# A change to a kernel

A Trainium2 kernel in raw Bass. Each change is traced through the code before it is run; then its result is given, and at the end why.

## The inputs

The reference program's inputs, by name, type and shape:

~~~text
x: float32 [1250, 768]
src: int32 [21250]
dst: int32 [21250]
edge_type_3: int32 [21250]
node_type_3: int32 [1250]
L0_gnn_node_emb: float32 [3, 128]
L0_gnn_w_rel1: float32 [3, 896, 896]
L0_gnn_w_root1: float32 [896, 896]
L0_gnn_b1: float32 [896]
L0_gnn_w_rel2: float32 [3, 896, 768]
L0_gnn_w_root2: float32 [896, 768]
L0_gnn_b2: float32 [768]
L0_gnn_w_rel3: float32 [3, 768, 768]
L0_gnn_w_root3: float32 [768, 768]
L0_gnn_b3: float32 [768]
~~~

## The kernel

This version passes the check below. Parts that the changes do not touch are left out, as marked.

~~~python
from contextlib import ExitStack
import concourse.bass as bass
from concourse import mybir
P = 128
N = 1250
E = 21250
NREL = 3
DX = 768
DT = 128
NTYPE = 3
D1 = DX + DT
EPS = 1e-5
TK = 125
NT = N // TK
NB = 3
BW = 418
NP = NB * BW
CH = 128
NCH = -(-E // CH) + 1
WIN = 28
NW = -(-N // WIN)
NWP = NW * WIN
DW = NREL * WIN
TH = NT // 2
HW = TH * DW
ONEHOTS = 4
MINV = 3
BANK = 512
K = [DX // P, D1 // P, DX // P]
KROOT = [K[0] + 1, K[1], K[2]]
OC = [D1 // P, DX // P, DX // P]
NL = 3
KMAX = 7
HALVES = 2
PIECES = (NREL + 1) * HALVES
WSLOTS = 4
KH = 4
F32 = mybir.dt.float32
F32R = mybir.dt.float32r
F16 = mybir.dt.float16
I32 = mybir.dt.int32
ALU = mybir.AluOpType
ACT = mybir.ActivationFunctionType
AX = mybir.AxisListType
def piece_chunks(layer, p):
    r, half = divmod(p, HALVES)
    k = KROOT[layer] if r == NREL else K[layer]
    mid = -(-k // 2)
    return (0, mid) if half == 0 else (mid, k)
def agg_base(layer, b):
    return sum(NB * NREL * K[x] for x in range(layer)) + b * NREL * K[layer]
def root_base(layer, b):
    return sum(NB * K[x] for x in range(layer)) + b * K[layer]
def out_base(layer, b):
    return sum(NB * OC[x] for x in range(layer)) + b * OC[layer]
def prep_base(layer):
    return sum(K[x] for x in range(layer))
def c_load_index(layer, b, r):
    return (layer * NB + b) * NREL + r
def c_slot(b, r):
    return (b * NREL + r) % 2
def c_loads_of_slot(layer, b, r):
    per_layer = [sum(c_slot(x, y) == s for x in range(NB) for y in range(NREL)) for s in range(2)]
    s = c_slot(b, r)
    return layer * per_layer[s] + sum(
        c_slot(x, y) == s for x in range(NB) for y in range(NREL) if (x, y) <= (b, r)
    )
def piece_dmas(layer, p):
    return 2 if layer == 0 and p == PIECES - 1 else 1
def w_loaded_value(layer, b, p):
    s = p % WSLOTS
    per = [16 * sum(piece_dmas(x, q) for q in range(s, PIECES, WSLOTS)) for x in range(NL)]
    before = sum(NB * OC[x] * per[x] for x in range(layer)) + b * OC[layer] * per[layer]
    within = 16 * sum(piece_dmas(layer, q) for q in range(s, p + 1, WSLOTS))
    return before + within, per[layer]
def build(nc, xT, x, src_cols, key_dst_cols, type_cols, dst_rows, node_cols, node_row, embT,
          w_emb, weights, biasT, out):
    with ExitStack() as ctx:
        def sb(name, shape, dt, stack=ctx):
            return stack.enter_context(nc.sbuf_tensor(name, shape, dt))
        def sem(name):
            return ctx.enter_context(nc.semaphore(name))
        def dram(name, shape, dt):
            return nc.dram_tensor(name, shape, dt).ap()
        counts_dram = dram("counts_dram", (NB, NREL, TK, NT, BW), F16)
        ew_dram = dram("ew_dram", (OC[0], P, P), F32)
        h_dram = [dram(f"h{layer + 1}T_dram", (OC[layer], P, NP), F32) for layer in range(NL)]
        hin = [xT, h_dram[0], h_dram[1]]
        hp = sb("h_parts", [P, 2, NT, KMAX * P], F16)
        cbuf = sb("count_slots", [P, 2, NT, BW], F16)
        invc = sb("inv_count", [P, NREL, NP], F32)
        ident = sb("ident", [P, P], F32)
        bias = sb("bias", [P, sum(OC)], F32)
        unscale = sb("unscale", [P, NL, KMAX], F32)
        scale = sb("scale", [P, 1], F32)
# ... lines 96 to 101 left out
        type_node = sb("type_node", [P, NT, 32], F16)
        type_row = sb("type_row", [P, NP], F16)
        ones16 = sb("ones16", [P, P], F16)
        xbufs = [cbuf[:, s].rearrange("p t n -> p (t n)").bitcast(F32)[:, 0:NP] for s in (1, 0)]
        bctx = ExitStack()
        csb = sb("counts", [P, NT, NREL, NWP], F16, bctx)
        row1h = sb("row_onehot", [P, ONEHOTS, TK], F16, bctx)
        col1h = sb("col_onehot", [P, ONEHOTS, NT * DW], F16, bctx)
        iota_row = sb("iota_row", [P, TK], F16, bctx)
        iota_col = sb("iota_col", [P, NT * DW], F16, bctx)
        win_no = sb("win_no", [P, NW], F32, bctx)
        e_int = sb("e_int", [P, 3, NCH], I32, bctx)
        e_tile = sb("e_tile", [P, NCH], F32, bctx)
        e_row = sb("e_row", [P, NCH], F32, bctx)
        e_win = sb("e_win", [P, NCH], F32, bctx)
        e_col = sb("e_col", [P, NCH], F32, bctx)
        win_col = sb("win_col", [P, 2, NCH], F32, bctx)
        HC = NCH // 2
# ... lines 120 to 129 left out
        before = sb("before", [NW, NW], F32, bctx)
# ... lines 131 to 136 left out
        emb_sb = sb("emb_sb", [P, 32], F32, bctx)
        wemb_sb = sb("wemb_sb", [P, NREL + 1, D1], F32, bctx)
        ew_sb = sb("ew_sb", [P, D1], F32, bctx)
        bctx.close()
        gt = sb("g_parts", [P, (NREL + 1) * KMAX, 2, BW], F32R)
        wraw = sb("w_raw", [P, WSLOTS, KH * P], F32)
        wp = sb("w_parts", [P, WSLOTS, 2, KH * P], F32R)
        gtmp = sb("g_tmp", [P, 2, BW], F32)
# ... lines 145 to 150 left out
        LX, LY, LSLOT = 0, DX, 2 * DX
        def ln_part(t, at, width):
            return ln[0:TK, bass.ds((t & 1) * LSLOT + DX + at, width)]
        ps = ctx.enter_context(nc.psum_tensor("ps", [P, 8, BANK], F32))
        psf = ps[:, :, :].rearrange("p b n -> p (b n)")
# ... lines 156 to 162 left out
        edge_cols = sem("edge_cols")
        limits = sem("limits")
        lim_mm = sem("lim_mm")
        ranges = sem("ranges")
        range_mm = sem("range_mm")
        table = sem("table")
        row_made = sem("row_made")
        win_cols = sem("win_cols")
        col_made = sem("col_made")
        onehot_used = sem("onehot_used")
        window_mm = sem("window_mm")
        window_out = sem("window_out")
        counts_stored = sem("counts_stored")
        degree_mm = sem("degree_mm")
        inv_steps = sem("inv_steps")
        types_made = sem("types_made")
        type_row_made = sem("type_row_made")
        ew_mm = sem("ew_mm")
        ew_out = sem("ew_out")
        ew_stored = sem("ew_stored")
        x_first_loaded = [sem(f"x_first_loaded{s}") for s in range(2)]
        x_loaded = sem("x_loaded")
        scale_steps = sem("scale_steps")
        x_scaled = sem("x_scaled")
        turned = sem("turned")
        hp_hi = sem("hp_hi")
        hp_lo = sem("hp_lo")
        c_loaded = [sem(f"c_loaded{s}") for s in range(2)]
# ... lines 191 to 213 left out
        out_stored = sem("out_stored")
        FREE2 = 2
        LN_STEPS = 4
        def visits_of(eng, w):
            return (eng.value_load(visits[0:1, bass.ds(w, 1)], min_val=0, max_val=NCH - MINV),
                    eng.value_load(visits[0:1, bass.ds(w + NW, 1)], min_val=MINV, max_val=NCH),
                    eng.value_load(visits[0:1, bass.ds(w + 2 * NW, 1)], min_val=0,
                                   max_val=NW * NCH))
        def chunk_of(first, i):
            return (first + i).with_bounds(min_val=0, max_val=NCH - 1)
        def wait_build_done(eng):
            eng.wait_ge(counts_stored, 16 * NREL * NB)
            eng.wait_ge(ew_stored, 16)
            eng.wait_ge(types_made, 1 + NT)
            eng.wait_ge(type_row_made, 1)
        def wait_counts_used(eng, layer, b, r):
            eng.wait_ge(agg_mm, agg_base(layer, b) + (r + 1) * K[layer])
            if layer == 0:
                eng.wait_ge(emb_mm, b * NREL + r + 1)
        NLN0 = OC[2]
        block = ctx.enter_context(nc.Block())
        @block.sync
        def _(sp):
            for c in range(2):
                sp.dma_start(xbufs[c], xT[c]).then_inc(x_first_loaded[c], 16)
            sp.dma_start(e_int[:, 0, :], src_cols).then_inc(edges_in, 16)
            sp.dma_start(e_int[:, 1, :], key_dst_cols).then_inc(edges_in, 16)
            sp.dma_start(e_int[:, 2, :], type_cols).then_inc(edges_in, 16)
            sp.dma_start(dst_int[:, :, :], dst_rows).then_inc(rows_in, 16)
            sp.dma_start(node_int[0:TK, :], node_cols).then_inc(types_in, 16)
            sp.dma_start(row_int[96:128, :], node_row.partition_broadcast(32)).then_inc(types_in, 16)
            sp.dma_start(wemb_sb[:, :, :], w_emb).then_inc(emb_in, 16)
            sp.wait_ge(zeroed, 1)
            sp.dma_start(emb_sb[:, 0:NTYPE], embT).then_inc(emb_in, 16)
            sp.dma_start(bias[:, :], biasT).then_inc(bias_in, 16)
            for b in range(NB):
                last = min(-(-(b + 1) * BW // WIN), NW)
                sp.wait_ge(window_out, FREE2 + last)
                for r in range(NREL):
                    sp.dma_start(counts_dram[b, r], csb[0:TK, :, r, b * BW:(b + 1) * BW])\
                      .then_inc(counts_stored, 16)
            for c in range(2, K[0]):
                sp.wait_ge(turned, c - 1)
                sp.dma_start(xbufs[c % 2], xT[c]).then_inc(x_first_loaded[c % 2], 16)
            def load_counts(layer, b, r):
                sp.dma_start(cbuf[0:TK, c_slot(b, r)], counts_dram[b, r])\
                  .then_inc(c_loaded[c_slot(b, r)], 16)
            def load_piece(layer, b, p, c):
                q = (out_base(layer, b) + c) * PIECES + p
                sp.wait_ge(w_lo, q + 1)
                k0, k1 = piece_chunks(layer, p)
                r = p // HALVES
                kx = min(k1, K[layer])
                sp.dma_start(wraw[:, p % WSLOTS, 0:(kx - k0) * P],
                             weights[layer][bass.ds(c, 1), r, :, k0 * P:kx * P]
                             .rearrange("a p n -> (a p) n"))\
                  .then_inc(w_loaded[p % WSLOTS], 16)
                if k1 > kx:
                    sp.dma_start(wraw[:, p % WSLOTS, (kx - k0) * P:(k1 - k0) * P],
                                 ew_dram[bass.ds(c, 1)].rearrange("a p n -> (a p) n"))\
                      .then_inc(w_loaded[p % WSLOTS], 16)
            for layer in range(NL):
                for b in range(NB):
                    if layer == 0 and b == 0:
                        sp.wait_ge(counts_stored, 16 * NREL * NB)
                        sp.wait_ge(turned, K[0])
                        load_counts(layer, b, 0)
                        wait_build_done(sp)
                    for p in range(WSLOTS):
                        load_piece(layer, b, p, 0)
                    if b == 0:
                        sp.wait_ge(turned, prep_base(layer + 1))
                        load_counts(layer, b, 1)
                    wait_counts_used(sp, layer, b, 0)
                    load_counts(layer, b, 2)
                    n0 = root_base(layer, b)
                    if layer:
                        sp.wait_ge(h_stored, 16 * (out_base(layer - 1, b) + OC[layer - 1]) + 16)
                    for k in range(K[layer]):
                        sp.wait_ge(root_lo, n0 + k + 1)
# ... lines 294 to 313 left out
        def _(pool):
            pool.sem_inc(g_lo, FREE2)
            pool.sem_inc(root_lo, FREE2)
            pool.iota(iota_row[:, :], [[1, TK]], base=0, channel_multiplier=0,
                      allow_small_or_imprecise_dtypes=True).then_inc(const_made, 1)
            pool.iota(iota_col[:, :], [[1, NT * DW]], base=1, channel_multiplier=0,
                      allow_small_or_imprecise_dtypes=True).then_inc(const_made, 1)
            pool.iota(win_no[:, :], [[1, NW]], base=0, channel_multiplier=0,
                      allow_small_or_imprecise_dtypes=True).then_inc(const_made, 1)
            pool.iota(w_start[:, 0:1], [[0, 1]], base=0, channel_multiplier=WIN,
                      allow_small_or_imprecise_dtypes=True).then_inc(const_made, 1)
            pool.iota(w_start[:, 1:2], [[0, 1]], base=WIN - 1, channel_multiplier=WIN,
                      allow_small_or_imprecise_dtypes=True).then_inc(const_made, 1)
            pool.iota(ch_up[:, :], [[1, NCH]], base=1, channel_multiplier=0,
                      allow_small_or_imprecise_dtypes=True).then_inc(const_made, 1)
            pool.iota(ch_down[:, :], [[-1, NCH]], base=NCH, channel_multiplier=0,
                      allow_small_or_imprecise_dtypes=True).then_inc(const_made, 1)
            pool.iota(iota_t[:, :], [[1, 32]], base=0, channel_multiplier=0,
                      allow_small_or_imprecise_dtypes=True).then_inc(const_made, 1)
            pool.iota(row_id[:, :], [[0, 1]], base=-96, channel_multiplier=1,
                      allow_small_or_imprecise_dtypes=True).then_inc(const_made, 1)
            pool.memset(ones32[:, :], 1.0).then_inc(const_made, 1)
            pool.memset(ones16[:, :], 1.0).then_inc(const_made, 1)
            pool.memset(eps[:, :], EPS).then_inc(const_made, 1)
            pool.memset(emb_sb[:, :], 0.0).then_inc(zeroed, 1)
            pool.wait_ge(const_made, 10)
            pool.affine_select(out=ident[:, :], in_=ones32[:, :], pattern=[[-1, P]], base=0,
# ... lines 341 to 345 left out
            def load_x(layer, c):
                n = prep_base(layer) - K[0] + c
                if n:
                    pool.wait_ge(x_loaded, n * 16)
                pool.dma_start(xbufs[0], hin[layer][c])\
                    .then_inc(x_loaded, 16)
            pool.wait_ge(types_in, 32)
            pool.tensor_copy(node_f[0:TK, :], node_int[0:TK, :]).then_inc(types_made, 1)
            pool.wait_ge(types_made, 1)
            for t in range(NT):
                pool.tensor_scalar(type_node[0:TK, t, :], iota_t[0:TK, :], node_f[0:TK, t:t + 1],
                                   None, ALU.is_equal).then_inc(types_made, 1)
            def low(layer, base, idx, tmp, at, hi_sem, hi_value, lo_sem):
                pool.wait_ge(hi_sem, hi_value)
                pool.tensor_tensor(gt[:, bass.ds(at, 1), 1, :].rearrange("p a n -> p (a n)"), tmp,
                                   gt[:, bass.ds(at, 1), 0, :].rearrange("p a n -> p (a n)")
                                   .bitcast(F32), ALU.subtract).then_inc(lo_sem, 1)
            for layer in range(NL):
                kk = K[layer]
# ... lines 365 to 387 left out
            def load_ln(t):
                if t:
                    pool.wait_ge(ln_turned, t)
                    pool.wait_ge(ln_loaded, t * 32)
                pool.dma_start(ln_z.rearrange("p (c n) -> p c n", c=OC[2]),
                               h_dram[2][:, :, bass.ds(t * TK, TK)].rearrange("c p n -> p c n"))\
                    .then_inc(ln_loaded, 16)
                pool.wait_ge(ln_done, t + 1)
                pool.dma_start(ln_part(t, LX, DX), x[bass.ds(t * TK, TK), :])\
                    .then_inc(ln_loaded, 16)
# ... lines 398 to 404 left out
        def _(act):
# ... lines 406 to 408 left out
            act.sem_inc(h_stored, 16)
            def scale_x(n, xbuf=xbufs[0]):
                act.wait_ge(scale_steps, 4 * (n + 1))
                act.activation(xbuf[:, 0:N], xbuf[:, 0:N], ACT.Copy, scale=scale[:, 0:1])\
                   .then_inc(x_scaled, 1)
            def high_x(n, c):
                act.wait_ge(turned, n + 1)
                act.activation(hp[0:TK, 0, :, bass.ds(c * P, P)],
                               psf[0:TK, 4 * BANK:4 * BANK + NT * P]
                               .rearrange("p (t d) -> p t d", t=NT), ACT.Copy).then_inc(hp_hi, 1)
            with act.Fori(0, NW) as w:
                act.wait_ge(window_mm, w + 1)
                s = w & 1
                win = bass.ds(w * WIN, WIN)
                for half in range(2):
                    last = act.activation(csb[0:TK, half * TH:(half + 1) * TH, :, win],
                                          psf[0:TK, bass.ds(s * (2 * BANK) + half * BANK, HW)]
                                          .rearrange("p (t r j) -> p t r j", t=TH, r=NREL), ACT.Copy)
                last.then_inc(window_out, 1)
            for c in range(K[0]):
                scale_x(c, xbufs[c % 2])
                high_x(c, c)
            act.wait_ge(ew_mm, 1)
            act.activation(ew_sb[:, :].rearrange("p (a n) -> p a n", a=2),
                           ps[:, 0:2, 0:D1 // 2], ACT.Copy).then_inc(ew_out, 1)
            act.wait_ge(ew_out, 1)
            act.dma_start(ew_dram.rearrange("c p j -> p c j"),
                          ew_sb[:, :].rearrange("p (c j) -> p c j", c=OC[0])).then_inc(ew_stored, 16)
            act.wait_ge(bias_in, 16)
            def g_high(at, tmp, ready, value, done):
                act.wait_ge(ready, value)
                act.activation(gt[:, bass.ds(at, 1), 0, :].rearrange("p a n -> p (a n)"), tmp,
                               ACT.Copy).then_inc(done, 1)
            def w_high(layer, b, p, c):
                first, per = w_loaded_value(layer, b, p)
                act.wait_ge(w_loaded[p % WSLOTS], c * per + first)
                q = (out_base(layer, b) + c) * PIECES + p
                act.wait_ge(w_used, q + 1)
                k0, k1 = piece_chunks(layer, p)
                act.activation(wp[:, p % WSLOTS, 0, 0:(k1 - k0) * P],
                               wraw[:, p % WSLOTS, 0:(k1 - k0) * P], ACT.Copy).then_inc(w_hi, 1)
            def relu_out(layer, b, c):
                n = out_base(layer, b) + c
# ... lines 452 to 459 left out
            def ln_std_of(t):
                act.wait_ge(ln_var, t + 2)
                act.activation(std[0:TK, 0:1], mean_var[0:TK, 1:2], ACT.Sqrt,
                               bias=eps[0:TK, 0:1]).then_inc(ln_std, 1)
            def store_ln(t):
                act.wait_ge(ln_done, FREE2 + t + 1)
                act.wait_ge(out_stored, 16 * t + 16)
                act.dma_start(out[bass.ds(t * TK, TK), :], ln_part(t, LY, DX)).then_inc(out_stored, 16)
            wait_build_done(act)
            for layer in range(NL):
                kk = K[layer]
                for b in range(NB):
                    n0, m0 = agg_base(layer, b), root_base(layer, b)
                    def agg_high(r, k):
                        n = n0 + r * kk + k
                        g_high(k + r * kk, gtmp[:, bass.ds(n & 1, 1), :].rearrange("p a n -> p (a n)"),
                               agg_mean, FREE2 + n + 1, g_hi)
                    if b == 0 and layer:
                        last = K[layer] - 1
                        agg_high(0, 0)
                        agg_high(0, 1)
# ... lines 481 to 528 left out
            act.wait_ge(out_stored, 16 * NT + 16)
            act.wait_ge(h_stored, 16 * (out_base(NL - 1, NB - 1) + OC[NL - 1]) + 16)
        @block.vector
        def _(dve):
            dve.sem_inc(agg_mean, FREE2)
            dve.sem_inc(w_lo, WSLOTS)
            dve.sem_inc(ln_done, FREE2)
            dve.sem_inc(ln_var, 1)
            def scale_of(layer, n, c, xbuf=xbufs[0]):
                if layer:
                    dve.wait_ge(x_loaded, (n - K[0] + 1) * 16)
                else:
                    dve.wait_ge(x_first_loaded[c % 2], (c // 2 + 1) * 16)
                dve.tensor_reduce(hmax[:, :], xbuf[:, 0:N], AX.X, ALU.max,
                                  apply_absolute_value=True).then_inc(scale_steps, 1)
                dve.wait_ge(scale_steps, 4 * n + 1)
                dve.tensor_scalar(hexp[:, :], hmax[:, :].bitcast(I32), 0xFF << 23, None,
                                  ALU.bitwise_and).then_inc(scale_steps, 1)
                dve.wait_ge(scale_steps, 4 * n + 2)
                u = unscale[:, layer, bass.ds(c, 1)].bitcast(I32)
                dve.tensor_scalar(u, hexp[:, :], float(14 << 23), float(13 << 23), ALU.max,
                                  ALU.subtract).then_inc(scale_steps, 1)
                dve.wait_ge(scale_steps, 4 * n + 3)
                dve.tensor_scalar(scale[:, :].bitcast(I32), u, -1.0, float(254 << 23), ALU.mult,
                                  ALU.add).then_inc(scale_steps, 1)
            def low_x(n, c):
                dve.wait_ge(hp_hi, n + 1)
                dve.tensor_tensor(hp[0:TK, 1, :, bass.ds(c * P, P)],
                                  psf[0:TK, 4 * BANK:4 * BANK + NT * P]
                                  .rearrange("p (t d) -> p t d", t=NT),
                                  hp[0:TK, 0, :, bass.ds(c * P, P)], ALU.subtract).then_inc(hp_lo, 1)
            dve.wait_ge(edges_in, 48)
            step = 0
            def quotient(out, a, by):
                nonlocal step
                dve.tensor_scalar(out, a, 1.0 / by, 0.5 / by - 0.5, ALU.mult, ALU.add)\
                   .then_inc(edge_cols, 1)
                dve.wait_ge(edge_cols, step + 1)
                dve.tensor_scalar(out, out, 1.5 * 2**23, 1.5 * 2**23, ALU.add, ALU.subtract)\
                   .then_inc(edge_cols, 1)
                dve.wait_ge(edge_cols, step + 2)
                step += 2
            def add_scaled(out, a, by, b):
                nonlocal step
                dve.scalar_tensor_tensor(out, a, float(by), b, ALU.mult, ALU.add)\
                   .then_inc(edge_cols, 1)
                dve.wait_ge(edge_cols, step + 1)
                step += 1
            quotient(e_tile[:, :], e_int[:, 0, :], TK)
            add_scaled(e_row[:, :], e_tile[:, :], -TK, e_int[:, 0, :])
            quotient(e_win[:, :], e_int[:, 1, :], WIN)
            add_scaled(e_col[:, :], e_win[:, :], -WIN, e_int[:, 1, :])
            add_scaled(e_col[:, :], e_int[:, 2, :], WIN, e_col[:, :])
            add_scaled(e_col[:, :], e_tile[:, :], DW, e_col[:, :])
            dve.tensor_scalar(e_col[:, :], e_col[:, :], 1.0, None, ALU.add).then_inc(edge_cols, 1)
            step += 1
            dve.wait_ge(rows_in, 16)
            dve.tensor_reduce(dst_lim[:, 0:2], dst_int[:, :, :], AX.X, ALU.min).then_inc(limits, 1)
            dve.tensor_reduce(dst_lim[:, 2:4], dst_int[:, :, :], AX.X, ALU.max).then_inc(limits, 1)
            dve.wait_ge(limits, 2)
# ... lines 589 to 610 left out
            dve.wait_ge(ranges, 9)
            dve.tensor_tensor(ends[:, 3:4], ends[:, 0:1], ends[:, 1:2], ALU.subtract).then_inc(ranges, 1)
            dve.tensor_scalar(ends[:, 2:3], ends[:, 1:2], float(NCH - MINV), None, ALU.min)\
               .then_inc(ranges, 1)
            dve.wait_ge(ranges, 11)
            dve.tensor_scalar(ends[:, 3:4], ends[:, 3:4], float(MINV), None, ALU.max).then_inc(ranges, 1)
            dve.wait_ge(range_mm, 1)
            dve.tensor_copy(visits[:, :], ps[0:1, 1, 0:3 * NW]).then_inc(table, 1)
            dve.wait_ge(table, 1)
            def window_cols(w):
                dve.scalar_tensor_tensor(win_col[:, bass.ds(w & 1, 1), :].rearrange("p a n -> p (a n)"),
                                         e_win[:, :], win_no[:, bass.ds(w, 1)], e_col[:, :],
                                         ALU.is_equal, ALU.mult).then_inc(win_cols, 1)
            def onehots(w, v, chunk, first):
                slot = bass.ds(v & (ONEHOTS - 1), 1)
                dve.wait_ge(onehot_used, v + 1)
                dve.tensor_scalar(row1h[:, slot, :].rearrange("p a n -> p (a n)"), iota_row[:, :],
                                  e_row[:, bass.ds(chunk, 1)], None, ALU.is_equal)\
                   .then_inc(row_made, 1)
                if first:
                    dve.wait_ge(win_cols, w + 1)
                dve.tensor_scalar(col1h[:, slot, :].rearrange("p a n -> p (a n)"), iota_col[:, :],
                                  win_col[:, bass.ds(w & 1, 1), bass.ds(chunk, 1)]
                                  .rearrange("p a n -> p (a n)"), None, ALU.is_equal)\
                   .then_inc(col_made, 1)
            with dve.Fori(0, NW) as w:
                first, n, v0 = visits_of(dve, w)
                window_cols(w)
                onehots(w, v0, first, True)
                with dve.Fori(1, n) as i:
                    onehots(w, v0 + i, chunk_of(first, i), False)
            for c in range(K[0]):
                scale_of(0, c, c, xbufs[c % 2])
                low_x(c, c)
            dve.memset(type_row[96:128, N:NP], 0.0)
            dve.wait_ge(types_in, 32)
            dve.tensor_scalar(type_row[96:128, 0:N], row_int[96:128, :], row_id[96:128, 0:1], None,
                              ALU.is_equal).then_inc(type_row_made, 1)
            wait_build_done(dve)
            def w_low(layer, b, p, c):
                q = (out_base(layer, b) + c) * PIECES + p
                dve.wait_ge(w_hi, q + 1)
                k0, k1 = piece_chunks(layer, p)
                n = (k1 - k0) * P
                dve.tensor_tensor(wp[:, p % WSLOTS, 1, 0:n], wraw[:, p % WSLOTS, 0:n],
                                  wp[:, p % WSLOTS, 0, 0:n].bitcast(F32), ALU.subtract)\
                   .then_inc(w_lo, 1)
# ... lines 658 to 674 left out
            for layer in range(NL):
                kk = K[layer]
                for b in range(NB):
                    n0 = agg_base(layer, b)
                    cols = slice(b * BW, (b + 1) * BW)
                    def inverse_counts(r):
                        if layer:
                            return
                        n = (b * NREL + r) * 3
                        degree = ps[:, 2, 0:BW]
                        dve.wait_ge(degree_mm, b * NREL + r + 1)
                        dve.tensor_scalar(cmax[:, :], degree, 1.0, None, ALU.max)\
                           .then_inc(inv_steps, 1)
                        dve.wait_ge(inv_steps, n + 1)
                        dve.reciprocal(cmax[:, :], cmax[:, :]).then_inc(inv_steps, 1)
                        dve.wait_ge(inv_steps, n + 2)
                        dve.scalar_tensor_tensor(invc[:, r, cols], degree, 0.0, cmax[:, :],
                                                 ALU.is_gt, ALU.mult).then_inc(inv_steps, 1)
                        dve.wait_ge(inv_steps, n + 3)
                    def mean(r, k):
                        n = n0 + r * kk + k
                        dve.wait_ge(agg_mm, n + 1)
                        dve.wait_ge(g_lo, n + 1)
                        dve.scalar_tensor_tensor(
                            gtmp[:, bass.ds(n & 1, 1), :].rearrange("p a n -> p (a n)"),
                            psf[:, bass.ds((n & 1) * BANK, BW)],
                            unscale[:, layer, bass.ds(k, 1)],
                            invc[:, r, cols], ALU.mult, ALU.mult).then_inc(agg_mean, 1)
                    if b == 0 and layer:
                        last = kk - 1
                        n1 = prep_base(layer)
                        mean(0, 0)
# ... lines 707 to 762 left out
        def _(pe):
            pe.sem_inc(onehot_used, ONEHOTS)
            pe.sem_inc(w_used, WSLOTS)
            def turn_x(n, xbuf=xbufs[0]):
                pe.wait_ge(x_scaled, n + 1)
                if not (isinstance(n, int) and n == 0):
                    pe.wait_ge(hp_lo, n)
                for t in range(NT):
                    last = pe.transpose(psf[0:TK, 4 * BANK + t * P:4 * BANK + (t + 1) * P],
                                        xbuf[:, t * TK:(t + 1) * TK], ident[:, :])
                last.then_inc(turned, 1)
            pe.wait_ge(const_made, 14)
            pe.wait_ge(limits, 6)
# ... lines 776 to 781 left out
            pe.matmul(ps[0:1, 1, NW:2 * NW], ends[:, 3:4], ident[0:NW, 0:NW], start=True, stop=True)
            pe.matmul(ps[0:1, 1, 2 * NW:3 * NW], ends[:, 3:4], before[:, :], start=True, stop=True)\
              .then_inc(range_mm, 1)
            pe.wait_ge(table, 1)
            def visit(w, v, first, last):
                pe.wait_ge(row_made, v + 1)
                pe.wait_ge(col_made, v + 1)
                slot = bass.ds(v & (ONEHOTS - 1), 1)
                rows = row1h[:, slot, :].rearrange("p a n -> p (a n)")
                for half in range(2):
                    m = pe.matmul(psf[0:TK, bass.ds((w & 1) * (2 * BANK) + half * BANK, HW)], rows,
                                  col1h[:, slot, half * HW:(half + 1) * HW]
                                  .rearrange("p a n -> p (a n)"), start=first, stop=last)
                return m
            with pe.Fori(0, NW) as w:
                _, n, v0 = visits_of(pe, w)
                pe.wait_ge(window_out, w + 1)
                visit(w, v0, True, False).then_inc(onehot_used, 1)
                with pe.Fori(1, n - 1) as i:
                    visit(w, v0 + i, False, False).then_inc(onehot_used, 1)
                visit(w, v0 + n - 1, False, True).then_inc(onehot_used, 1)
                pe.matmul(ps[0:1, 7, 0:1], ones16[:, 0:1], ones16[:, 0:1], start=True, stop=True)\
                  .then_inc(window_mm, 1)
            for c in range(K[0]):
                turn_x(c, xbufs[c % 2])
            pe.wait_ge(emb_in, 32)
            pe.wait_ge(window_out, FREE2 + NW)
            for r in range(NREL + 1):
                for j in range(2):
                    last = pe.matmul(ps[32 * r:32 * r + 32, j, 0:D1 // 2], emb_sb[:, :],
                                     wemb_sb[:, r, j * (D1 // 2):(j + 1) * (D1 // 2)],
                                     start=True, stop=True)
            last.then_inc(ew_mm, 1)
            pe.wait_ge(ew_out, 1)
            def degrees(b, r):
                if b or r:
                    pe.wait_ge(inv_steps, 3 * (b * NREL + r))
                pe.wait_ge(out_relu, FREE2 + out_base(0, b))
                for t in range(NT):
                    last = pe.matmul(ps[:, 2, 0:BW], ones16[0:TK, :], cbuf[0:TK, c_slot(b, r), t, :],
                                     start=(t == 0), stop=(t == NT - 1))
                last.then_inc(degree_mm, 1)
            def aggregate(layer, b, r, k):
                n = agg_base(layer, b) + r * K[layer] + k
                pe.wait_ge(agg_mean, n + 1)
                pe.wait_ge(hp_lo, prep_base(layer) + k + 1)
                for part in range(2):
                    for t in range(NT):
                        last = pe.matmul(psf[:, bass.ds((n & 1) * BANK, BW)],
                                         hp[0:TK, part, t, bass.ds(k * P, P)],
                                         cbuf[0:TK, c_slot(b, r), t, :],
                                         start=(part == 0 and t == 0), stop=(part == 1 and t == NT - 1))
                last.then_inc(agg_mm, 1)
                return last
# ... lines 836 to 859 left out
            def turn_ln(t):
                pe.wait_ge(ln_loaded, t * 32 + 32)
                pe.wait_ge(ln_var, t + 1)
                for c in range(OC[2]):
                    last = pe.transpose(psf[0:TK, 4 * BANK + c * P:4 * BANK + (c + 1) * P],
                                        ln_z[:, c * TK:(c + 1) * TK], ident[:, :])
                last.then_inc(ln_turned, 1)
            for layer in range(NL):
                for b in range(NB):
                    for r in range(NREL):
                        pe.wait_ge(c_loaded[c_slot(b, r)], 16 * c_loads_of_slot(layer, b, r))
                        if layer == 0:
                            degrees(b, r)
                        if b == 0 and r == 0 and layer:
                            for k in range(3):
                                aggregate(layer, b, r, k)
                            turn_x(prep_base(layer) + K[layer] - 1)
# ... lines 877 to 906 left out
def kernel(x, src, dst, edge_type_3, node_type_3, L0_gnn_node_emb, L0_gnn_w_rel1, L0_gnn_w_root1,
# ... lines 908 to 916 left out
    def by_column(a):
        return a.reshape(NCH, CH).T
    def tiled(w_rel, w_root, k):
        w = np.concatenate([np.asarray(w_rel), np.asarray(w_root)[None]])[:, :k * P]
        oc = w.shape[2] // P
        return w.reshape(NREL + 1, k, P, oc, P).transpose(3, 0, 2, 1, 4).reshape(oc, NREL + 1, P, k * P)
# ... lines 923 to 943 left out
    t = {name: nc.dram_tensor(name, a.shape, mybir.dt.from_np(a.dtype), kind="ExternalInput").ap()
         for name, a in arrays.items()}
    out = nc.dram_tensor("out", (N, DX), F32, kind="ExternalOutput").ap()
# ... lines 947 to 952 left out
~~~

## The check

Each version is built for the chip and then run in the instruction-level simulator with its race detector on. The run must end, and the outputs must be finite and agree with the reference within bounds. A version can fail by a data race, a semaphore race, a deadlock, NaN or inf, wrong values, a read of memory that it has not written, or a refusal by the build. The simulator fills memory that was never written with NaN and refuses most reads of bytes that still belong to an earlier tile.

## Change 1, to the kernel above

~~~diff
--- before.py
+++ after.py
@@ -24,7 +24,10 @@
 TH = NT // 2
 HW = TH * DW
 ONEHOTS = 4
-MINV = 3
+HEAD = 3
+MINV = HEAD + 2
+RG_BITS = 5
+RG = 1 << RG_BITS
 BANK = 512
 K = [DX // P, D1 // P, DX // P]
 KROOT = [K[0] + 1, K[1], K[2]]
@@ -86,7 +89,6 @@
         ew_dram = dram("ew_dram", (OC[0], P, P), F32)
         h_dram = [dram(f"h{layer + 1}T_dram", (OC[layer], P, NP), F32) for layer in range(NL)]
         hin = [xT, h_dram[0], h_dram[1]]
-        hp = sb("h_parts", [P, 2, NT, KMAX * P], F16)
         cbuf = sb("count_slots", [P, 2, NT, BW], F16)
         invc = sb("inv_count", [P, NREL, NP], F32)
         ident = sb("ident", [P, P], F32)
@@ -102,14 +104,15 @@
         type_node = sb("type_node", [P, NT, 32], F16)
         type_row = sb("type_row", [P, NP], F16)
         ones16 = sb("ones16", [P, P], F16)
-        xbufs = [cbuf[:, s].rearrange("p t n -> p (t n)").bitcast(F32)[:, 0:NP] for s in (1, 0)]
+        xbuf1 = sb("x_chunk", [P, NP], F32)
+        xbufs = [cbuf[:, 1].rearrange("p t n -> p (t n)").bitcast(F32)[:, 0:NP], xbuf1[:, :]]
         bctx = ExitStack()
+        row1h = sb("row_onehot", [P, NCH, TK], F16, bctx)
         csb = sb("counts", [P, NT, NREL, NWP], F16, bctx)
-        row1h = sb("row_onehot", [P, ONEHOTS, TK], F16, bctx)
         col1h = sb("col_onehot", [P, ONEHOTS, NT * DW], F16, bctx)
         iota_row = sb("iota_row", [P, TK], F16, bctx)
         iota_col = sb("iota_col", [P, NT * DW], F16, bctx)
-        win_no = sb("win_no", [P, NW], F32, bctx)
+        win_no = sb("win_no", [P, NW + 1], F32, bctx)
         e_int = sb("e_int", [P, 3, NCH], I32, bctx)
         e_tile = sb("e_tile", [P, NCH], F32, bctx)
         e_row = sb("e_row", [P, NCH], F32, bctx)
@@ -138,6 +141,7 @@
         wemb_sb = sb("wemb_sb", [P, NREL + 1, D1], F32, bctx)
         ew_sb = sb("ew_sb", [P, D1], F32, bctx)
         bctx.close()
+        hp = sb("h_parts", [P, 2, NT, KMAX * P], F16)
         gt = sb("g_parts", [P, (NREL + 1) * KMAX, 2, BW], F32R)
         wraw = sb("w_raw", [P, WSLOTS, KH * P], F32)
         wp = sb("w_parts", [P, WSLOTS, 2, KH * P], F32R)
@@ -166,13 +170,14 @@
         ranges = sem("ranges")
         range_mm = sem("range_mm")
         table = sem("table")
-        row_made = sem("row_made")
+        row_diff = sem("row_diff")
+        row_steps = sem("row_steps")
         win_cols = sem("win_cols")
         col_made = sem("col_made")
         onehot_used = sem("onehot_used")
         window_mm = sem("window_mm")
         window_out = sem("window_out")
-        counts_stored = sem("counts_stored")
+        counts_stored = [sem(f"counts_stored{b}") for b in range(NB)]
         degree_mm = sem("degree_mm")
         inv_steps = sem("inv_steps")
         types_made = sem("types_made")
@@ -214,6 +219,7 @@
         out_stored = sem("out_stored")
         FREE2 = 2
         LN_STEPS = 4
+        E_ROW_STEPS = 3
         def visits_of(eng, w):
             return (eng.value_load(visits[0:1, bass.ds(w, 1)], min_val=0, max_val=NCH - MINV),
                     eng.value_load(visits[0:1, bass.ds(w + NW, 1)], min_val=MINV, max_val=NCH),
@@ -222,7 +228,8 @@
         def chunk_of(first, i):
             return (first + i).with_bounds(min_val=0, max_val=NCH - 1)
         def wait_build_done(eng):
-            eng.wait_ge(counts_stored, 16 * NREL * NB)
+            for b in range(NB):
+                eng.wait_ge(counts_stored[b], 16 * NREL)
             eng.wait_ge(ew_stored, 16)
             eng.wait_ge(types_made, 1 + NT)
             eng.wait_ge(type_row_made, 1)
@@ -234,30 +241,35 @@
         block = ctx.enter_context(nc.Block())
         @block.sync
         def _(sp):
-            for c in range(2):
-                sp.dma_start(xbufs[c], xT[c]).then_inc(x_first_loaded[c], 16)
             sp.dma_start(e_int[:, 0, :], src_cols).then_inc(edges_in, 16)
             sp.dma_start(e_int[:, 1, :], key_dst_cols).then_inc(edges_in, 16)
             sp.dma_start(e_int[:, 2, :], type_cols).then_inc(edges_in, 16)
             sp.dma_start(dst_int[:, :, :], dst_rows).then_inc(rows_in, 16)
+            for c in range(2):
+                sp.dma_start(xbufs[c], xT[c]).then_inc(x_first_loaded[c], 16)
             sp.dma_start(node_int[0:TK, :], node_cols).then_inc(types_in, 16)
             sp.dma_start(row_int[96:128, :], node_row.partition_broadcast(32)).then_inc(types_in, 16)
             sp.dma_start(wemb_sb[:, :, :], w_emb).then_inc(emb_in, 16)
             sp.wait_ge(zeroed, 1)
             sp.dma_start(emb_sb[:, 0:NTYPE], embT).then_inc(emb_in, 16)
             sp.dma_start(bias[:, :], biasT).then_inc(bias_in, 16)
+            def load_first_x(c):
+                sp.wait_ge(turned, c - 1)
+                sp.dma_start(xbufs[c % 2], xT[c]).then_inc(x_first_loaded[c % 2], 16)
+            def load_counts(layer, b, r):
+                sp.dma_start(cbuf[0:TK, c_slot(b, r)], counts_dram[b, r])\
+                  .then_inc(c_loaded[c_slot(b, r)], 16)
+            load_first_x(2)
             for b in range(NB):
                 last = min(-(-(b + 1) * BW // WIN), NW)
                 sp.wait_ge(window_out, FREE2 + last)
                 for r in range(NREL):
                     sp.dma_start(counts_dram[b, r], csb[0:TK, :, r, b * BW:(b + 1) * BW])\
-                      .then_inc(counts_stored, 16)
-            for c in range(2, K[0]):
-                sp.wait_ge(turned, c - 1)
-                sp.dma_start(xbufs[c % 2], xT[c]).then_inc(x_first_loaded[c % 2], 16)
-            def load_counts(layer, b, r):
-                sp.dma_start(cbuf[0:TK, c_slot(b, r)], counts_dram[b, r])\
-                  .then_inc(c_loaded[c_slot(b, r)], 16)
+                      .then_inc(counts_stored[b], 16)
+            sp.wait_ge(counts_stored[0], 16 * NREL)
+            load_counts(0, 0, 0)
+            for c in range(3, K[0]):
+                load_first_x(c)
             def load_piece(layer, b, p, c):
                 q = (out_base(layer, b) + c) * PIECES + p
                 sp.wait_ge(w_lo, q + 1)
@@ -275,9 +287,6 @@
             for layer in range(NL):
                 for b in range(NB):
                     if layer == 0 and b == 0:
-                        sp.wait_ge(counts_stored, 16 * NREL * NB)
-                        sp.wait_ge(turned, K[0])
-                        load_counts(layer, b, 0)
                         wait_build_done(sp)
                     for p in range(WSLOTS):
                         load_piece(layer, b, p, 0)
@@ -318,7 +327,7 @@
                       allow_small_or_imprecise_dtypes=True).then_inc(const_made, 1)
             pool.iota(iota_col[:, :], [[1, NT * DW]], base=1, channel_multiplier=0,
                       allow_small_or_imprecise_dtypes=True).then_inc(const_made, 1)
-            pool.iota(win_no[:, :], [[1, NW]], base=0, channel_multiplier=0,
+            pool.iota(win_no[:, :], [[1, NW + 1]], base=0, channel_multiplier=0,
                       allow_small_or_imprecise_dtypes=True).then_inc(const_made, 1)
             pool.iota(w_start[:, 0:1], [[0, 1]], base=0, channel_multiplier=WIN,
                       allow_small_or_imprecise_dtypes=True).then_inc(const_made, 1)
@@ -349,6 +358,13 @@
                     pool.wait_ge(x_loaded, n * 16)
                 pool.dma_start(xbufs[0], hin[layer][c])\
                     .then_inc(x_loaded, 16)
+            pool.wait_ge(edge_cols, E_ROW_STEPS)
+            for g in range(0, NCH, RG):
+                n = min(RG, NCH - g)
+                pool.tensor_tensor(row1h[:, g:g + n, :],
+                                   iota_row[:, :].unsqueeze(1).to_broadcast([P, n, TK]),
+                                   e_row[:, g:g + n].unsqueeze(2).to_broadcast([P, n, TK]),
+                                   ALU.subtract).then_inc(row_diff, 1)
             pool.wait_ge(types_in, 32)
             pool.tensor_copy(node_f[0:TK, :], node_int[0:TK, :]).then_inc(types_made, 1)
             pool.wait_ge(types_made, 1)
@@ -416,6 +432,23 @@
                 act.activation(hp[0:TK, 0, :, bass.ds(c * P, P)],
                                psf[0:TK, 4 * BANK:4 * BANK + NT * P]
                                .rearrange("p (t d) -> p t d", t=NT), ACT.Copy).then_inc(hp_hi, 1)
+            def row_onehots(group):
+                g = group * RG
+                n = min(RG, NCH - g)
+                rows = row1h[:, g:g + n, :]
+                act.wait_ge(row_diff, group + 1)
+                act.activation(rows, rows, ACT.Square).then_inc(row_steps, 1)
+                act.wait_ge(row_steps, 2 * group + 1)
+                act.activation(rows, rows, ACT.Relu, bias=1.0, scale=-1.0).then_inc(row_steps, 1)
+            scale_x(0, xbufs[0])
+            act.wait_ge(ew_mm, 1)
+            act.activation(ew_sb[:, :].rearrange("p (a n) -> p a n", a=2),
+                           ps[:, 2:4, 0:D1 // 2], ACT.Copy).then_inc(ew_out, 1)
+            act.wait_ge(ew_out, 1)
+            act.dma_start(ew_dram.rearrange("c p j -> p c j"),
+                          ew_sb[:, :].rearrange("p (c j) -> p c j", c=OC[0])).then_inc(ew_stored, 16)
+            for group in range(-(-NCH // RG)):
+                row_onehots(group)
             with act.Fori(0, NW) as w:
                 act.wait_ge(window_mm, w + 1)
                 s = w & 1
@@ -425,15 +458,8 @@
                                           psf[0:TK, bass.ds(s * (2 * BANK) + half * BANK, HW)]
                                           .rearrange("p (t r j) -> p t r j", t=TH, r=NREL), ACT.Copy)
                 last.then_inc(window_out, 1)
-            for c in range(K[0]):
-                scale_x(c, xbufs[c % 2])
-                high_x(c, c)
-            act.wait_ge(ew_mm, 1)
-            act.activation(ew_sb[:, :].rearrange("p (a n) -> p a n", a=2),
-                           ps[:, 0:2, 0:D1 // 2], ACT.Copy).then_inc(ew_out, 1)
-            act.wait_ge(ew_out, 1)
-            act.dma_start(ew_dram.rearrange("c p j -> p c j"),
-                          ew_sb[:, :].rearrange("p (c j) -> p c j", c=OC[0])).then_inc(ew_stored, 16)
+            high_x(0, 0)
+            scale_x(1, xbufs[1])
             act.wait_ge(bias_in, 16)
             def g_high(at, tmp, ready, value, done):
                 act.wait_ge(ready, value)
@@ -474,7 +500,14 @@
                         n = n0 + r * kk + k
                         g_high(k + r * kk, gtmp[:, bass.ds(n & 1, 1), :].rearrange("p a n -> p (a n)"),
                                agg_mean, FREE2 + n + 1, g_hi)
-                    if b == 0 and layer:
+                    if b == 0 and layer == 0:
+                        for k in range(kk):
+                            if k + 2 < kk:
+                                scale_x(k + 2, xbufs[k % 2])
+                            if k + 1 < kk:
+                                high_x(k + 1, k + 1)
+                            agg_high(0, k)
+                    elif b == 0:
                         last = K[layer] - 1
                         agg_high(0, 0)
                         agg_high(0, 1)
@@ -539,6 +572,8 @@
                     dve.wait_ge(x_loaded, (n - K[0] + 1) * 16)
                 else:
                     dve.wait_ge(x_first_loaded[c % 2], (c // 2 + 1) * 16)
+                if not (isinstance(n, int) and n == 0):
+                    dve.wait_ge(x_scaled, n)
                 dve.tensor_reduce(hmax[:, :], xbuf[:, 0:N], AX.X, ALU.max,
                                   apply_absolute_value=True).then_inc(scale_steps, 1)
                 dve.wait_ge(scale_steps, 4 * n + 1)
@@ -557,6 +592,7 @@
                                   psf[0:TK, 4 * BANK:4 * BANK + NT * P]
                                   .rearrange("p (t d) -> p t d", t=NT),
                                   hp[0:TK, 0, :, bass.ds(c * P, P)], ALU.subtract).then_inc(hp_lo, 1)
+            scale_of(0, 0, 0, xbufs[0])
             dve.wait_ge(edges_in, 48)
             step = 0
             def quotient(out, a, by):
@@ -576,6 +612,7 @@
                 step += 1
             quotient(e_tile[:, :], e_int[:, 0, :], TK)
             add_scaled(e_row[:, :], e_tile[:, :], -TK, e_int[:, 0, :])
+            assert step == E_ROW_STEPS
             quotient(e_win[:, :], e_int[:, 1, :], WIN)
             add_scaled(e_col[:, :], e_win[:, :], -WIN, e_int[:, 1, :])
             add_scaled(e_col[:, :], e_int[:, 2, :], WIN, e_col[:, :])
@@ -621,27 +658,26 @@
                 dve.scalar_tensor_tensor(win_col[:, bass.ds(w & 1, 1), :].rearrange("p a n -> p (a n)"),
                                          e_win[:, :], win_no[:, bass.ds(w, 1)], e_col[:, :],
                                          ALU.is_equal, ALU.mult).then_inc(win_cols, 1)
-            def onehots(w, v, chunk, first):
-                slot = bass.ds(v & (ONEHOTS - 1), 1)
+            def col_onehot(w, v, chunk, first):
                 dve.wait_ge(onehot_used, v + 1)
-                dve.tensor_scalar(row1h[:, slot, :].rearrange("p a n -> p (a n)"), iota_row[:, :],
-                                  e_row[:, bass.ds(chunk, 1)], None, ALU.is_equal)\
-                   .then_inc(row_made, 1)
                 if first:
                     dve.wait_ge(win_cols, w + 1)
-                dve.tensor_scalar(col1h[:, slot, :].rearrange("p a n -> p (a n)"), iota_col[:, :],
+                dve.tensor_scalar(col1h[:, bass.ds(v & (ONEHOTS - 1), 1), :]
+                                  .rearrange("p a n -> p (a n)"), iota_col[:, :],
                                   win_col[:, bass.ds(w & 1, 1), bass.ds(chunk, 1)]
                                   .rearrange("p a n -> p (a n)"), None, ALU.is_equal)\
                    .then_inc(col_made, 1)
+            window_cols(0)
             with dve.Fori(0, NW) as w:
                 first, n, v0 = visits_of(dve, w)
-                window_cols(w)
-                onehots(w, v0, first, True)
-                with dve.Fori(1, n) as i:
-                    onehots(w, v0 + i, chunk_of(first, i), False)
-            for c in range(K[0]):
-                scale_of(0, c, c, xbufs[c % 2])
-                low_x(c, c)
+                col_onehot(w, v0, first, True)
+                window_cols(w + 1)
+                for i in range(1, HEAD):
+                    col_onehot(w, v0 + i, chunk_of(first, i), False)
+                with dve.Fori(HEAD, n) as i:
+                    col_onehot(w, v0 + i, chunk_of(first, i), False)
+            scale_of(0, 1, 1, xbufs[1])
+            low_x(0, 0)
             dve.memset(type_row[96:128, N:NP], 0.0)
             dve.wait_ge(types_in, 32)
             dve.tensor_scalar(type_row[96:128, 0:N], row_int[96:128, :], row_id[96:128, 0:1], None,
@@ -700,7 +736,16 @@
                             psf[:, bass.ds((n & 1) * BANK, BW)],
                             unscale[:, layer, bass.ds(k, 1)],
                             invc[:, r, cols], ALU.mult, ALU.mult).then_inc(agg_mean, 1)
-                    if b == 0 and layer:
+                    if b == 0 and layer == 0:
+                        for k in range(kk):
+                            if k + 2 < kk:
+                                scale_of(0, k + 2, k + 2, xbufs[k % 2])
+                            if k + 1 < kk:
+                                low_x(k + 1, k + 1)
+                            if k == 0:
+                                inverse_counts(0)
+                            mean(0, k)
+                    elif b == 0:
                         last = kk - 1
                         n1 = prep_base(layer)
                         mean(0, 0)
@@ -782,37 +827,38 @@
             pe.matmul(ps[0:1, 1, NW:2 * NW], ends[:, 3:4], ident[0:NW, 0:NW], start=True, stop=True)
             pe.matmul(ps[0:1, 1, 2 * NW:3 * NW], ends[:, 3:4], before[:, :], start=True, stop=True)\
               .then_inc(range_mm, 1)
-            pe.wait_ge(table, 1)
-            def visit(w, v, first, last):
-                pe.wait_ge(row_made, v + 1)
-                pe.wait_ge(col_made, v + 1)
-                slot = bass.ds(v & (ONEHOTS - 1), 1)
-                rows = row1h[:, slot, :].rearrange("p a n -> p (a n)")
-                for half in range(2):
-                    m = pe.matmul(psf[0:TK, bass.ds((w & 1) * (2 * BANK) + half * BANK, HW)], rows,
-                                  col1h[:, slot, half * HW:(half + 1) * HW]
-                                  .rearrange("p a n -> p (a n)"), start=first, stop=last)
-                return m
-            with pe.Fori(0, NW) as w:
-                _, n, v0 = visits_of(pe, w)
-                pe.wait_ge(window_out, w + 1)
-                visit(w, v0, True, False).then_inc(onehot_used, 1)
-                with pe.Fori(1, n - 1) as i:
-                    visit(w, v0 + i, False, False).then_inc(onehot_used, 1)
-                visit(w, v0 + n - 1, False, True).then_inc(onehot_used, 1)
-                pe.matmul(ps[0:1, 7, 0:1], ones16[:, 0:1], ones16[:, 0:1], start=True, stop=True)\
-                  .then_inc(window_mm, 1)
-            for c in range(K[0]):
-                turn_x(c, xbufs[c % 2])
+            turn_x(0, xbufs[0])
             pe.wait_ge(emb_in, 32)
-            pe.wait_ge(window_out, FREE2 + NW)
             for r in range(NREL + 1):
                 for j in range(2):
-                    last = pe.matmul(ps[32 * r:32 * r + 32, j, 0:D1 // 2], emb_sb[:, :],
+                    last = pe.matmul(ps[32 * r:32 * r + 32, 2 + j, 0:D1 // 2], emb_sb[:, :],
                                      wemb_sb[:, r, j * (D1 // 2):(j + 1) * (D1 // 2)],
                                      start=True, stop=True)
             last.then_inc(ew_mm, 1)
             pe.wait_ge(ew_out, 1)
+            pe.wait_ge(table, 1)
+            def visit(w, v, chunk, first, end):
+                after = chunk if end is None else end
+                pe.wait_ge(row_steps, (after >> RG_BITS << 1) + 2)
+                pe.wait_ge(col_made, v + 1)
+                rows = row1h[:, bass.ds(chunk, 1), :].rearrange("p a n -> p (a n)")
+                for half in range(2):
+                    m = pe.matmul(psf[0:TK, bass.ds((w & 1) * (2 * BANK) + half * BANK, HW)], rows,
+                                  col1h[:, bass.ds(v & (ONEHOTS - 1), 1), half * HW:(half + 1) * HW]
+                                  .rearrange("p a n -> p (a n)"), start=first, stop=end is not None)
+                return m
+            with pe.Fori(0, NW) as w:
+                first, n, v0 = visits_of(pe, w)
+                pe.wait_ge(window_out, w + 1)
+                visit(w, v0, first, True, None).then_inc(onehot_used, 1)
+                for i in range(1, HEAD):
+                    visit(w, v0 + i, chunk_of(first, i), False, None).then_inc(onehot_used, 1)
+                with pe.Fori(HEAD, n - 1) as i:
+                    visit(w, v0 + i, chunk_of(first, i), False, None).then_inc(onehot_used, 1)
+                visit(w, v0 + n - 1, chunk_of(first, n - 1), False, first + n).then_inc(onehot_used, 1)
+                pe.matmul(ps[0:1, 7, 0:1], ones16[:, 0:1], ones16[:, 0:1], start=True, stop=True)\
+                  .then_inc(window_mm, 1)
+            turn_x(1, xbufs[1])
             def degrees(b, r):
                 if b or r:
                     pe.wait_ge(inv_steps, 3 * (b * NREL + r))
@@ -870,7 +916,12 @@
                         pe.wait_ge(c_loaded[c_slot(b, r)], 16 * c_loads_of_slot(layer, b, r))
                         if layer == 0:
                             degrees(b, r)
-                        if b == 0 and r == 0 and layer:
+                        if b == 0 and r == 0 and layer == 0:
+                            for k in range(K[0]):
+                                aggregate(layer, b, r, k)
+                                if k + 2 < K[0]:
+                                    turn_x(k + 2, xbufs[k % 2])
+                        elif b == 0 and r == 0:
                             for k in range(3):
                                 aggregate(layer, b, r, k)
                             turn_x(prep_base(layer) + K[layer] - 1)
~~~

### Trace

1. Hunks, in order.
- Constants: `HEAD = 3`, `MINV = 5`, `RG = 32`.
- `hp` moves to after `bctx.close()`. `xbuf1` is new (1254*4 = 5016 bytes), and `xbufs` becomes (cbuf slot 1, `xbuf1`). `row1h` becomes [P, 168, 125], placed first in `bctx`. `win_no` gets 46 columns.
- Semaphores: `row_made` gives way to `row_diff` and `row_steps`; `counts_stored` becomes one per b.
- sp: edge loads come first, x chunk 2 is loaded early, counts (0,0,0) load after `counts_stored[0]`, then x 3..5.
- Pool: six broadcast subtractions into `row1h`.
- ACT: `scale_x(0)`, ew copy (banks 2,3) and `row_onehots` come before the windows; the other x work moves into layer 0.
- DVE: `scale_of(0)` goes first, and the later `scale_of` calls get a new `x_scaled` wait; the loop makes only column one-hots, with `window_cols(w + 1)` one window ahead; `scale_of` and `low_x` join the means.
- PE: `turn_x(0)` and ew come before the windows, rows are taken by chunk, and turns 2..5 go between aggregates.

2. Row one-hot values. NCH = 167 + 1 = 168, so there are 6 groups, the last being 160..167 with n = 8. `iota_row - e_row` is an integer in about -124..124, exact in F16. `ACT.Square` gives at most 15376, finite in F16, and `Relu` with `bias=1.0, scale=-1.0` gives 1 at zero and 0 elsewhere. Pool touches SBUF only. `e_row` is complete at `edge_cols` 3 (quotient 2, add_scaled 1), matching `E_ROW_STEPS`. `iota_row` is Pool's own first iota, behind `pool.wait_ge(const_made, 10)`. The Trainium skill's ScalarE page allows an immediate bias, and says cheap functions such as relu are in every table set.

3. Does PE wait for the right group? `row_steps` gains 2 per group, 12 in all. Chunk 0 waits for 2, chunk 40 for 4. The last visit waits by `first + n`, at most 168; 168 >> 5 = 5 gives 12, reachable. ACT issues all six groups before its window loop, and from other engines they need only `row_diff`. Its other wait there is `ew_mm`, which PE raises before windows. No cycle.

4. Visit bounds. `first` is capped at 163 and n is raised to at least 5, so first + n stays within 168. A window starting at 165 visits 163..167; extra chunks contribute zero through `is_equal` on the window number. PE makes 1 + 2 + (n - 4) + 1 = n visits, and DVE makes 1 + 2 + (n - 3) = n. For n = 5 both make 5, so `onehot_used` and `col_made` agree.

5. Does `window_cols(w + 1)` damage a slot in use? At w = 2 it writes `win_col` slot 1, last read by window 1's visits, all earlier on DVE. `onehot_used` at v0 + 1 proves only visits through v0 - 4 used, so no semaphore covers the last three of those reads. The order needed is write after read on one engine, with `col_onehot(w, v0, ...)` between. The Trainium skill's TensorE page gives VectorE a strict FIFO, and its VectorE page warns about read-after-write, which is a different hazard. The new read is covered: `win_cols` reaches w + 1 from the previous trip, or from `window_cols(0)`. At w = 44 the index is 45, inside 46 columns.

6. PSUM before windows. `turn_x(0)` writes 1280 columns from bank 4, so banks 4..6. ew uses banks 2,3; PE waits `ew_out` before windows reach banks 2,3, and `table` before they reuse bank 1. The first `emb_sb` read waits `emb_in` 32. Earlier PE range lines are partly left out, but the printed bank-1 read by DVE does not meet these banks.

7. The removed `window_out` 47 wait. Could `degrees` (bank 2) or the first aggregate (bank 0) overtake the last ACT copies? `turn_x(1)` precedes both and waits `hp_lo` 1, which follows `hp_hi` 1, raised by `high_x(0, 0)` behind all 45 window copies in ACT's FIFO. `window_out` itself already relies on the later of two copies standing for both. That replaces the lost wait.

8. Aliasing. `hp` takes 35840 bytes where `row1h` has 42000. Its first write is `high_x(0, 0)`, after `window_mm` 45, which a PE matmul after every row read raises. `gt` begins in the row1h tail and covers `csb`, `col1h` and the iotas; its writes follow `wait_build_done(act)` and so all counts stores. Window 44 ends near chunk 166 and waits `row_steps` 12, so tail writes are finished too. The extra `window_cols(45)` precedes later `col_made` increments on DVE, which PE awaits. `wraw` follows `wait_build_done(sp)`; `ew_sb` is released by `ew_stored`.

9. x buffers. Chunk 2 overwrites slot 1 after `turned` 1, chunk 3 overwrites `xbuf1` after `turned` 2. Counts (0,0,0) enter slot 0, which no x view now uses. Counts (0,0,1) enter slot 1 after `turned` 6. `counts_stored[0]` needs 48, the full sum of its three DMAs, and window_out 2 + 15 covers 420 columns, at least the 418 stored. `scale` is rewritten only after `x_scaled` n, so ACT has read the previous value.

10. Layer 0 cycle test.
- DVE trip 0: `scale_of(2)` needs x_first_loaded[0] 32 and x_scaled 2; low 1 needs `turned` 2; then degrees' result, then mean 0.
- PE: aggregate 0, turn 2 (x_scaled 3, hp_lo 2), aggregate 1, turn 3.
- Trip 1: scale 3 needs x3, loaded after turned 2; low 2 needs turned 3, from turn 2, with hp_lo 2 already given; mean 1 follows aggregate 1.
- Trip 3: scale 5 needs x5, loaded after turned 4; turn 4 follows aggregate 2, whose agg_mean 3 comes from mean 0.
- Trip 4: high 5 needs turned 6; turn 5 follows aggregate 3, whose agg_mean 4 comes from mean 1.
- sp reaches weight loads after turned 4; nothing in these trips needs weights.

Every wait points backward.

11. Left-out branches: the `elif` bodies and what follows on ACT, DVE and PE are partly unseen; the printed conditions partition the cases correctly if an `else` holds the ordinary path. Space after the build grows by 5016 bytes, and the left-out buffers prevent a total.

12. Forecast: a pass. The riskiest new access is `hp` over `row1h`, closed by `act.wait_ge(window_mm, w + 1)` on the last trip. Remaining doubt lies in the unseen space total and in the same-engine reuse of `win_col`.

Verdict before the run: it passes the check (chance of passing: 77 in 100).

### Result

The version failed with a data race.

~~~text
RaceCondition: Single-core race (core 0)
WRITE(win_col) without proper synchronization with prior op READ(win_col) which is DVE instruction #37, but this WRITE is only synchronized with DVE instructions through #36.
Prior Instruction I-5244 : DVE TensorScalarPtr out=[dt.float16@col_onehot_set:R[DVE_tmp_5242][[3360, 128], [1, 840]]] in=[dt.float16@iota_col_set:[[840, 128], [1, 840]], dt.float32@win_col_set:R[DVE_tmp_5251][[336, 128], [1, 1]]] op0=AluOpType.is_equal reverse0=False op1=AluOpType.bypass reverse1=False apply_transpose=False is_tensor_scalar_addr=False is_scalar_tensor_tensor=False is_tensor_tensor_scan=False negate_second_output=False  update:S[col_made]++1
Current Instruction I-5208 : DVE TensorScalarPtr out=[dt.float32@win_col_set:R[DVE_tmp_5206][[336, 128], [1, 168]]] in=[dt.float32@e_win_set:[[168, 128], [1, 168]], dt.float32@win_no_set:R[DVE_tmp_5211][[46, 128], [1, 1]], dt.float32@e_col_set:[[168, 128], [1, 168]]] op0=AluOpType.is_equal reverse0=False op1=AluOpType.mult reverse1=False apply_transpose=False is_tensor_scalar_addr=False is_scalar_tensor_tensor=True is_tensor_tensor_scan=False negate_second_output=False  update:S[win_cols]++1
~~~

## Trying a fix

Step 5 of the trace found that no semaphore covers the last three reads, then accepted FIFO order. The message rejects that: `window_cols(w + 1)` is the WRITE of `win_col`, and the uncovered READ is DVE instruction #37, while synchronization ends at #36. A completion wait is needed.

~~~diff
--- before.py
+++ after.py
@@ -672,4 +672,5 @@
                 first, n, v0 = visits_of(dve, w)
                 col_onehot(w, v0, first, True)
+                dve.wait_ge(col_made, v0 + 1)
                 window_cols(w + 1)
                 for i in range(1, HEAD):
~~~

`col_made` at `v0 + 1` counts every column one-hot issued so far, including all of window w - 1, so its reads of the reused slot are complete. Later increments come after the wait, and the needed ones are already issued before it, so neither a semaphore race nor a deadlock is expected. No space is added. The remaining risk is a second fault in the new layer 0 interleaving or in left-out branches, which the early stop hid. Chance of passing: 80 in 100.

The patched version passed the check.

The run confirms that completing the earlier one-hots before `window_cols(w + 1)` removes the reported race and hides no second fault from this check; it was not run on a chip. The wait cures the fault but asks for one one-hot more than needed: `v0 + 1` includes this trip's first, which reads the other slot. A wait for `v0` would cover the reads in question. The rest of the change stays.

## Why change 1 failed

The checker requires a proven completion even between two DVE instructions, as the run shows. Before the change, `window_cols(w)` opened trip w, so the next trip's `win_cols` wait covered the whole preceding trip.

On a chip harm is unlikely, not run. The Trainium skill gives VectorE a strict FIFO, and `col_onehot(w, v0, first, True)` stands between. Its measured warning concerns a read after a write, while this is a write after a read.

The trace in hindsight. Step 5 went wrong. It found the exact gap, then closed it with "The Trainium skill's TensorE page gives VectorE a strict FIFO". It assumed that queue order satisfies a race detector for a write after a read.

The printed code argued otherwise. On DVE's own results it places waits such as `dve.wait_ge(scale_steps, 4 * n + 1)`, though that one guards a read after a write, and in the earlier version the `win_cols` wait of trip w - 1 covered every read of trip w - 2. Issuing `window_cols` one window ahead weakened that cover: the `win_cols` wait of trip w now proves window w - 1 only through its first one-hot, and step 5 did not compare the two.

Step 12 repeated the error by ranking `hp` over `row1h` as the riskiest access while leaving `win_col` as residual doubt. Step 8's argument that `window_cols(45)` "precedes later `col_made` increments on DVE" is of another kind, and it holds: PE waits for those increments, and such a wait also covers the DVE instructions before them.

Two smaller slips did no harm. The summary in step 1 sends all the other ACT x work into layer 0, though `high_x(0, 0)` and `scale_x(1, xbufs[1])` stay before it, and its DVE line passes over `scale_of(0, 1, 1, xbufs[1])` and `low_x(0, 0)`, which stay before the means too. Step 3 names `ew_mm` as ACT's only other wait there, though `scale_steps` and `ew_out` are awaited too.

To carry over. When a producer into a two-slot buffer is moved one trip earlier, recount which reads of the old slot its remaining waits prove complete. Under this checker queue order between two DVE instructions does not cover the rest.
